# Re-ordering the last graph layer, the diagonal adds, the degree inverses and the batch hand-over across engines

A Trainium2 kernel in raw Bass, reviewed for correctness before it was run.

## The reference

~~~python
import numpy as np
import jax
import jax.numpy as jnp
def _softmax(x, axis=-1):
    return jax.nn.softmax(x, axis=axis)
def _gelu(x):
    return jax.nn.gelu(x, approximate=True)
def _silu(x):
    return jax.nn.silu(x)
def _sigmoid(x):
    return jax.nn.sigmoid(x)
def _layernorm(x, axis=-1, eps=1e-05):
    m = jnp.mean(x, axis=axis, keepdims=True)
    v = jnp.var(x, axis=axis, keepdims=True)
    return (x - m) / jnp.sqrt(v + eps)
def _scatter_add(tgt, idx, src, axis=0):
    return tgt.at[idx].add(src)
def _segment_sum(src, seg, n):
    return jax.ops.segment_sum(src, seg, n)
kernel_name = 'mk_adj_resnorm_d4_adj_r2_cd297c'
def setup_inputs(seed: int=0):
    np.random.seed(seed)
    _w = jnp.asarray
    def _rec_inputs():
        import jax
        import jax.numpy as jnp
        _gk = jax.random.key(seed)
        x = -0.000929 + 1 * jax.random.normal(jax.random.fold_in(_gk, 1), (8, 2048, 64), jnp.float32)
        _w = (1.0 + jnp.arange(2048, dtype=jnp.float32)) ** (-0.5)
        _w = _w / _w.mean()
        _pij = jnp.clip(0.0078125 * _w[:, None] * _w[None, :], 0.0, 1.0)
        _a = jax.random.uniform(jax.random.fold_in(_gk, 2), (8, 2048, 2048)) < _pij
        _a = jnp.logical_or(_a, jnp.eye(2048, dtype=bool))
        _af = _a.astype(jnp.float32)
        _af = _af * jax.random.uniform(jax.random.fold_in(_gk, 3), (8, 2048, 2048), jnp.float32, 0.05, 1)
        adj = _af
        _nm = jnp.ones((8, 2048), dtype=bool)
        nodemask = jnp.where(_nm, 1.0, 0.0).astype(jnp.float32)
        return (x, adj, nodemask)
    x, adj, nodemask = _rec_inputs()
    def _L0_gnn_setup():
        import jax, jax.numpy as jnp
        import numpy as np
        B, N, C, R = (4, 2048, 64, 16)
        EPS = 1e-12
        key = jax.random.key(seed)
        k_x, k_w, k_u = jax.random.split(key, 3)
        x = jax.random.normal(k_x, (B, N, C), dtype=jnp.float32)
        W = jax.random.uniform(k_w, (B, N, N), dtype=jnp.float32)
        U = 0.01 * jax.random.normal(k_u, (N, R), dtype=jnp.float32)
        w_scale = jnp.asarray(1.0, dtype=jnp.float32)
        return {'x': x, 'W': W, 'U': U, 'w_scale': w_scale}
    _L0_gnn_all = _L0_gnn_setup()
    _L0_gnn_in = {k: v for k, v in _L0_gnn_all.items() if k in ('U', 'w_scale')}
    del _L0_gnn_all
    def _L1_gnn_setup():
        import jax, jax.numpy as jnp
        import numpy as np
        NORM = 1.0
        def _glorot(key, shape):
            fan_in, fan_out = shape
            lim = float(np.sqrt(6.0 / (fan_in + fan_out)))
            return jax.random.uniform(key, shape, jnp.float32, -lim, lim)
        def _gcn_layer(h, adj, W, b):
            msg = h @ W + b
            agg = jnp.einsum('bij,bjd->bid', adj, msg) / NORM
            return jax.nn.relu(agg)
        key = jax.random.key(seed)
        ks = jax.random.split(key, 12)
        B, N = (8, 1024)
        latent, hidden, out_dim = (64, 128, 64)
        inp = {'latent_features': jax.random.normal(ks[0], (B, N, latent), jnp.float32), 'adjacency_matrix': jax.random.uniform(ks[1], (B, N, N), jnp.float32), 'node_mask': jnp.ones((B, N, 1), jnp.float32), 'W0': _glorot(ks[2], (latent, hidden)), 'b0': jnp.zeros((hidden,), jnp.float32), 'W1': _glorot(ks[3], (hidden, hidden)), 'b1': jnp.zeros((hidden,), jnp.float32), 'W2': _glorot(ks[4], (hidden, hidden)), 'b2': jnp.zeros((hidden,), jnp.float32), 'Wout': _glorot(ks[5], (hidden, out_dim)), 'bout': jnp.zeros((out_dim,), jnp.float32)}
        return inp
    _L1_gnn_all = _L1_gnn_setup()
    _L1_gnn_in = {k: v for k, v in _L1_gnn_all.items() if k in ('W0', 'b0', 'W1', 'b1', 'W2', 'b2', 'Wout', 'bout')}
    del _L1_gnn_all
    def _L2_gnn_setup():
        import jax, jax.numpy as jnp
        import numpy as np
        from math import sqrt
        B, N, C_IN, C_OUT = (4, 2048, 64, 64)
        key = jax.random.key(seed)
        k1, k2, k3, k4 = jax.random.split(key, 4)
        X = jax.random.normal(k1, (B, N, C_IN), dtype=jnp.float32)
        A = jax.random.uniform(k2, (B, N, N), dtype=jnp.float32)
        std = sqrt(2.0 / C_IN)
        W_neighbors = jax.random.normal(k3, (C_IN, C_OUT), dtype=jnp.float32) * std
        W_self = jax.random.normal(k4, (C_IN, C_OUT), dtype=jnp.float32) * std
        bias = jnp.zeros((1, C_OUT), dtype=jnp.float32)
        return {'X': X, 'A': A, 'W_neighbors': W_neighbors, 'W_self': W_self, 'bias': bias}
    _L2_gnn_all = _L2_gnn_setup()
    _L2_gnn_in = {k: v for k, v in _L2_gnn_all.items() if k in ('W_neighbors', 'W_self', 'bias')}
    del _L2_gnn_all
    def _L3_gnn_setup():
        import jax, jax.numpy as jnp
        import numpy as np
        B, N, F, U = (16, 1024, 64, 64)
        key = jax.random.key(seed)
        k1, k2, k3 = jax.random.split(key, 3)
        node_features = jax.random.normal(k1, (B, N, F), dtype=jnp.float32)
        adjacency_matrix = (jax.random.uniform(k2, (B, N, N)) < 0.01).astype(jnp.float32)
        kernel = jax.random.normal(k3, (F, U), dtype=jnp.float32) * (1.0 / np.sqrt(F))
        return {'node_features': node_features, 'adjacency_matrix': adjacency_matrix, 'kernel': kernel}
    _L3_gnn_all = _L3_gnn_setup()
    _L3_gnn_in = {k: v for k, v in _L3_gnn_all.items() if k in ('kernel',)}
    del _L3_gnn_all
    return {'x': x, 'adj': adj, 'nodemask': nodemask, 'L0_gnn_U': _L0_gnn_in['U'], 'L0_gnn_w_scale': _L0_gnn_in['w_scale'], 'L1_gnn_W0': _L1_gnn_in['W0'], 'L1_gnn_b0': _L1_gnn_in['b0'], 'L1_gnn_W1': _L1_gnn_in['W1'], 'L1_gnn_b1': _L1_gnn_in['b1'], 'L1_gnn_W2': _L1_gnn_in['W2'], 'L1_gnn_b2': _L1_gnn_in['b2'], 'L1_gnn_Wout': _L1_gnn_in['Wout'], 'L1_gnn_bout': _L1_gnn_in['bout'], 'L2_gnn_W_neighbors': _L2_gnn_in['W_neighbors'], 'L2_gnn_W_self': _L2_gnn_in['W_self'], 'L2_gnn_bias': _L2_gnn_in['bias'], 'L3_gnn_kernel': _L3_gnn_in['kernel']}
def reference(x, adj, nodemask, L0_gnn_U, L0_gnn_w_scale, L1_gnn_W0, L1_gnn_b0, L1_gnn_W1, L1_gnn_b1, L1_gnn_W2, L1_gnn_b2, L1_gnn_Wout, L1_gnn_bout, L2_gnn_W_neighbors, L2_gnn_W_self, L2_gnn_bias, L3_gnn_kernel):
    import jax
    import jax.numpy as jnp
    def _L0_gnn_ref(x, W, U, w_scale):
        import jax, jax.numpy as jnp
        import numpy as np
        B, N, C, R = (4, 2048, 64, 16)
        EPS = 1e-12
        Ws = 0.5 * (W + jnp.swapaxes(W, -1, -2))
        A = jax.nn.sigmoid(U @ U.T)
        K = Ws * A[None, :, :]
        deg = jnp.maximum(K.sum(axis=-1), EPS)
        d = jax.lax.rsqrt(deg)
        K = K * d[:, :, None] * d[:, None, :]
        return w_scale * jnp.einsum('bnm,bmc->bnc', K, x)
    def _L1_gnn_ref(latent_features, adjacency_matrix, node_mask, W0, b0, W1, b1, W2, b2, Wout, bout):
        import jax, jax.numpy as jnp
        import numpy as np
        NORM = 1.0
        def _glorot(key, shape):
            fan_in, fan_out = shape
            lim = float(np.sqrt(6.0 / (fan_in + fan_out)))
            return jax.random.uniform(key, shape, jnp.float32, -lim, lim)
        def _gcn_layer(h, adj, W, b):
            msg = h @ W + b
            agg = jnp.einsum('bij,bjd->bid', adj, msg) / NORM
            return jax.nn.relu(agg)
        h = _gcn_layer(latent_features, adjacency_matrix, W0, b0)
        h = _gcn_layer(h, adjacency_matrix, W1, b1)
        h = _gcn_layer(h, adjacency_matrix, W2, b2)
        return (h @ Wout + bout) * node_mask
    def _L2_gnn_ref(X, A, W_neighbors, W_self, bias):
        import jax, jax.numpy as jnp
        import numpy as np
        from math import sqrt
        B, N, C_IN, C_OUT = (4, 2048, 64, 64)
        deg = jnp.sum(A, axis=1)[..., None]
        inv_deg = jnp.where(deg != 0, 1.0 / deg, 0.0)
        message = jnp.einsum('bij,bjc->bic', A, X) * inv_deg
        out = message @ W_neighbors + X @ W_self + bias
        return out
    def _L3_gnn_ref(node_features, adjacency_matrix, kernel):
        import jax, jax.numpy as jnp
        import numpy as np
        B, N, F, U = (16, 1024, 64, 64)
        n = adjacency_matrix.shape[-1]
        adj = adjacency_matrix + jnp.eye(n, dtype=adjacency_matrix.dtype)
        row_sum = jnp.sum(adj, axis=-1)
        d_inv_sqrt = jnp.where(row_sum > 0, row_sum ** (-0.5), 0.0)
        norm_adj = d_inv_sqrt[:, :, None] * adj * d_inv_sqrt[:, None, :]
        transformed = jnp.einsum('bnf,fu->bnu', node_features, kernel)
        out = jnp.einsum('bnm,bmu->bnu', norm_adj, transformed)
        return jax.nn.relu(out)
    x = _layernorm(x + _L0_gnn_ref(x, adj, L0_gnn_U, L0_gnn_w_scale), axis=-1)
    x = _layernorm(x + _L1_gnn_ref(x, adj, nodemask[..., None], L1_gnn_W0, L1_gnn_b0, L1_gnn_W1, L1_gnn_b1, L1_gnn_W2, L1_gnn_b2, L1_gnn_Wout, L1_gnn_bout), axis=-1)
    x = _layernorm(x + _L2_gnn_ref(x, adj, L2_gnn_W_neighbors, L2_gnn_W_self, L2_gnn_bias), axis=-1)
    x = _layernorm(x + _L3_gnn_ref(x, adj, L3_gnn_kernel), axis=-1)
    return x
_drawn_inputs = setup_inputs
def setup_inputs(seed=0):
    import zlib
    import numpy as np
    out = dict(_drawn_inputs(seed))
    spreads = {'L1_gnn_b0': (0.0, 0.1),
     'L1_gnn_b1': (0.0, 0.1),
     'L1_gnn_b2': (0.0, 0.8),
     'L1_gnn_bout': (0.0, 2.0),
     'L2_gnn_bias': (0.0, 0.1)}
    factors = {'L0_gnn_U': 64.0}
    for name, (base, spread) in spreads.items():
        noise = np.random.default_rng([zlib.crc32(name.encode()), seed]).standard_normal(out[name].shape)
        drawn = base * np.exp(spread * noise) if base else spread * noise
        out[name] = jnp.asarray(drawn.astype(out[name].dtype))
    for name, factor in factors.items():
        out[name] = (out[name] * factor).astype(out[name].dtype)
    return out
~~~

## The kernel before

This version passed the check below.

Parts that the change does not touch are left out, as marked.

~~~python
from contextlib import ExitStack
import numpy as np
import concourse.bass as bass
from concourse import mybir
def adjacency_stack_kernel(
    nc: bass.Bass,
    x: bass.AP,
    adj: bass.AP,
    nodemask: bass.AP,
    U: bass.AP,
    w_scale: bass.AP,
    W0: bass.AP,
    b0: bass.AP,
    W1: bass.AP,
    b1: bass.AP,
    W2: bass.AP,
    b2: bass.AP,
    Wout: bass.AP,
    bout: bass.AP,
    W_neighbors: bass.AP,
    W_self: bass.AP,
    bias: bass.AP,
    W_l3: bass.AP,
    out: bass.AP,
):
# ... lines 26 to 28 left out
    ALU = mybir.AluOpType
    ACT = mybir.ActivationFunctionType
    X = mybir.AxisListType.X
    B, N, C = x.shape
    HID = W1.shape[0]
    R = U.shape[1]
    P = 128
    T = N // P
    G = 4
    NG = T // G
    GN = G * P
    SLOTS = 4
    T_LOADS = T // SLOTS
    K_LOADS = (T - SLOTS) // SLOTS
    LOADS = T_LOADS + K_LOADS
    HI_SLOTS, LO_SLOTS = 4, 3
    TILES = NG * T // 2
    LO_CUT = 352
    MSG_AFTER = [[None, None, None, 2], [TILES // 2 + 2, TILES // 2 + 6, 2, 4]]
    DMA = 16
    POOL_COLS = [704] + [1216] * (T - 1)
    ACT_COLS = 9
    OUT_AFTER, SUM_AFTER, VAR_AFTER, POWER_AFTER, NORM_AFTER = (18, 20), (21, 25), (22, 26), (23, 27), (24, 28)
    MASK_AFTER, X1M_AFTER = 10, 14
    DEG_EPS = 1e-12
    LN_EPS = 1e-5
    HALF = N // 2
    assert P == 2 * C and HID == P and T == 16 and NG == 4
    with ExitStack() as ctx:
        def sb(name, shape, dt=fp32):
            return ctx.enter_context(nc.sbuf_tensor(name, shape, dt))
        def sem(name):
            return ctx.enter_context(nc.semaphore(name))
        adjT = sb("adjT", [P, T, N])
        rows_at = nc.sbuf_base
        rows = sb("rows", [P, SLOTS, N])
        work_at = nc.sbuf_base
        work = sb("work", [P, 3, N])
        assert work_at == rows_at + SLOTS * N * 4
        adj_hi = nc.alloc_sbuf_tensor_at("adj_hi", [P, HI_SLOTS, 2, GN], fp32r, offset=rows_at)
# ... lines 69 to 81 left out
        wks = sb("wks", [P, C])
        ident = sb("ident", [P, P])
        b0b = sb("b0b", [P, HID])
        b1b = sb("b1b", [P, HID])
# ... lines 86 to 91 left out
        rowpart = sb("rowpart", [P, 2, T])
        rowsum = sb("rowsum", [P, T])
        colsum = sb("colsum", [P, T])
        kpart = sb("kpart", [P, T, 2])
        deg = sb("deg", [P, T])
        dl0 = sb("dl0", [P, T])
        dw = sb("dw", [P, T])
        invdeg = sb("invdeg", [P, T])
        dinv = sb("dinv", [P, T])
        tiny = sb("tiny", [P, 3, T])
        stats = sb("stats", [P, G, 6])
        moments = sb("moments", [P, G, 2])
# ... lines 104 to 123 left out
        ps = ctx.enter_context(nc.psum_tensor("ps", [P, 8, 512], fp32))
# ... lines 125 to 217 left out
        def _(sp):
            sp.dma_start(u_nat, U.rearrange("(t p) r -> p t r", p=P)).then_inc(u_loaded, DMA)
            def load_T(b, I):
                if I >= SLOTS:
                    sp.wait_ge(row_flipped, b * 2 * T + 2 * (I - SLOTS + 1))
                    sp.wait_ge(row_summed, b * 2 * T + 2 * (I - SLOTS + 1))
                sp.dma_start(rows[:, I % SLOTS, :], rows_of(b, I)).then_inc(row_loaded[I % SLOTS], DMA)
            def load_K(b, J, src):
                sp.wait_ge(pool_added, b * T + (T - SLOTS - J))
                sp.wait_ge(dve_added, b * T + (T - SLOTS - J))
                sp.wait_ge(half_summed, b * T + (T - SLOTS - J))
                sp.dma_start(rows[:, J % SLOTS, :], src).then_inc(row_loaded[J % SLOTS], DMA)
            def store(b, g):
                sp.wait_ge(x_ready, b * X_ALL + (X_L3 + g + 1))
# ... lines 232 to 253 left out
            def batch(b, last, after=B):
# ... lines 255 to 257 left out
                if not last:
                    sp.wait_ge(acc_done, b * ACC_ALL + (ACC_C + NG))
                    for I in (1, 2, 0):
                        load_T(b + 1, I)
# ... lines 262 to 279 left out
        def _(pe):
# ... lines 281 to 289 left out
            pe.wait_ge(u_ready, 2 * NG)
            def flip_row(b, I):
                pe.wait_ge(row_loaded[I % SLOTS], T_loaded(b, I))
                for h in range(2):
                    if I >= 1:
                        pe.wait_ge(adjT_ready, b * 2 * T + (2 * (I - 1) + h + 1))
                    for j in range(T // 2):
                        last = pe.transpose(ps[:, 4 + 2 * h + j // G, (j % G) * P:(j % G + 1) * P],
# ... lines 298 to 320 left out
            def narrow_product(feats, g, bank):
                for k in range(0, T, 2):
                    last = narrow(bank, g, feats, k)
                last.then_inc(acc_done, 1)
            def post(ready, value, lhs, rhs, bank, at=0):
                pe.wait_ge(ready, value)
# ... lines 327 to 329 left out
            def batch(b, is_last):
                def product(i, half):
# ... lines 332 to 337 left out
                    if half == 1:
                        last.then_inc(k_used, 1)
                pe.wait_ge(adjT_ready, b * 2 * T + 2 * T)
                for i in range(T):
                    J = T - 1 - i
# ... lines 343 to 354 left out
                for half in range(2):
# ... lines 356 to 359 left out
                    last.then_inc(post_done, 2)
                def first_two(ready, base, feats, tail):
                    for q in range(NG):
                        pe.wait_ge(ready, base + (q + 1))
                        for g in range(2):
                            for k in range(q * G, (q + 1) * G, 2):
                                last = narrow(g, g, feats, k)
                            if q == NG - 1:
                                last.then_inc(acc_done, 1)
                            if q == 0 and g == 0:
                                tail()
# ... lines 371 to 391 left out
                for k in range(0, T, 2):
                    last = narrow(3, 3, xa, k)
                    if k + 2 == T // 2:
                        hidden(2)
                        message(0, 0, w1)
                        message(0, 1, w1)
                last.then_inc(acc_done, 1)
                message(0, 2, w1)
                for layer in range(2):
                    for n in range(TILES):
                        if n < T and n % 4 == 0:
                            pe.wait_ge(msg_ready, b * 2 * NG + (layer * NG + n // 4 + 1))
                        wide_piece(b, layer, n)
                        if layer == 0 and n == 0:
                            hidden(3)
                        for m, g in behind(MSG_AFTER, layer, n):
                            message(m, g, (w1, w2)[m])
                        if layer == 1 and n in OUT_AFTER:
                            out_layer(pe, b, OUT_AFTER.index(n))
                out_layer(pe, b, 2)
                first_two(x_ready, b * X_ALL + X_L1, xa, lambda: out_layer(pe, b, 3))
                for v in range(2):
                    for u in range(v * G, (v + 1) * G):
                        last = pe.transpose(ps[:, 6 + v, (u % G) * P:(u % G + 1) * P],
                                            xa[:, 2 * u:2 * u + 2, :].rearrange("p t c -> p (t c)"), ident[:, :])
                    last.then_inc(xT_done, 1)
                def post_L2(g):
                    if g >= 2:
                        pe.wait_ge(post_read, b * X_ALL + (X_L2 + g - 1))
                    pe.wait_ge(xT_ready, b * 2 + (g // 2 + 1))
                    for v in range(G // 2):
                        pe.matmul(ps[:, 4 + g % 2, (G + 2 * v) * C:(G + 2 * v + 2) * C],
                                  xT[:, g * G // 2 + v, :], wss[:, :], start=True, stop=True)
                    post(agg_ready, b * AGG_ALL + (AGG_L2 + g + 1), lambda c: agg[:, g % 2, c * P:(c + 1) * P],
                         wns[:, :], 4 + g % 2).then_inc(post_done, 1)
                narrow_product(xa, 2, 2)
                post_L2(0)
                post_L2(1)
                for k in range(0, T, 2):
                    last = narrow(3, 3, xa, k)
                    if k == G:
                        post_L2(2)
                last.then_inc(acc_done, 1)
                def post_L3(g):
                    if g >= 1:
                        pe.wait_ge(post_read, b * X_ALL + (X_L3 + g))
                    post(agg_ready, b * AGG_ALL + (AGG_L3 + g + 1), lambda c: agg[:, g % 2, c * P:(c + 1) * P],
                         wks[:, :], 3).then_inc(post_done, 1)
                for g in range(NG):
                    pe.wait_ge(eye_added, b * NG + (g + 1))
                    for k in range(0, T, 2):
                        if g == 0 and k % G == 0:
                            pe.wait_ge(ys_ready, b * NG + (k // G + 1))
                        last = narrow(g % 3, g, ys, k)
                        if k + 2 == T:
                            last.then_inc(acc_done, 1)
                        if g == 0 and k + 2 == G:
                            post_L2(3)
                        if g >= 1 and k % 4 == 2 and not is_last:
                            flip_row(b + 1, (g - 1) * G + k // 4)
                    if g >= 1:
                        post_L3(g - 1)
                for c in range(G):
                    if not is_last:
                        flip_row(b + 1, (NG - 1) * G + c)
                    if c == 0:
                        post_L3(NG - 1)
            def out_layer(pe, b, g):
                if g >= 2:
                    pe.wait_ge(post_read, b * X_ALL + (X_L1 + g - 1))
                post(h_ready, b * 3 * NG + (2 * NG + g + 1), lambda c: hT[:, (g * G + c) * P:(g * G + c + 1) * P],
                     wout[:, :], 4 + g % 2).then_inc(post_done, 1)
            for I in range(T):
                flip_row(0, I)
            pe.wait_ge(const_loaded, CONSTS * DMA)
            with pe.Fori(0, B - 1) as b:
                batch(b, False)
            batch(B - 1, True)
        @block.scalar
        def _(act):
            for side, dst in enumerate((ustat, umov)):
                for q in range(NG):
                    act.wait_ge(u_flipped, side * NG + q + 1)
                    act.activation(dst[:, q * GN:(q + 1) * GN], ps[:, side * NG + q, 0:GN // 2].bitcast(bf16),
                                   ACT.Copy).then_inc(u_ready, 1)
            def keep_row(b, I):
                for h in range(2):
                    act.wait_ge(row_flipped, b * 2 * T + (2 * I + h + 1))
                    act.activation(adjT[:, h * T // 2:(h + 1) * T // 2, I * P:(I + 1) * P],
                                   ps[:, 4 + 2 * h:6 + 2 * h, :].rearrange("p a (j n) -> p (a j) n", n=P),
                                   ACT.Copy).then_inc(adjT_ready, 1)
            def batch(b, is_last):
                def scale_features(i):
                    J = T - 1 - i
# ... lines 486 to 491 left out
                for i in range(T):
                    for h in range(2):
                        if i >= 1 and h == 1:
                            scale_features(i - 1)
                        act.wait_ge(logits_done, b * 2 * T + (2 * i + h + 1))
                        act.activation(ps[:, 4 + 2 * h:6 + 2 * h, :], ps[:, 4 + 2 * h:6 + 2 * h, :],
                                       ACT.Sigmoid).then_inc(sigmoid_done, 1)
                    J = T - 1 - i
                    act.wait_ge(row_loaded[J % SLOTS], K_loaded(b, J))
                    if i == 0:
                        act.wait_ge(dve_added, b * T + 1)
                    act.activation(ps[:, 2:4, :].rearrange("p a n -> p (a n)"), rows[:, J % SLOTS, HALF:N], ACT.Copy,
                                   accum_out=rowpart[:, 1, J:J + 1]).then_inc(half_summed, 1)
                    act.wait_ge(half_summed, b * T + (i + 1))
# ... lines 506 to 509 left out
                def keep_agg(acc, g, bank):
                    act.wait_ge(acc_done, b * ACC_ALL + (acc + g + 1))
                    act.activation(agg[:, g % 2, :], ps[:, bank, :], ACT.Copy).then_inc(agg_ready, 1)
                def relu(src, g):
                    act.activation(hT[:, g * GN:(g + 1) * GN], ps[:, src, :], ACT.Relu).then_inc(h_ready, 1)
                def sum_columns(lo, hi):
                    for j in range(lo, hi):
                        act.activation(adj_hi[:, 0:2, :, :].rearrange("p s a n -> p (s a n)"), adjT[:, j, :], ACT.Copy,
                                       accum_out=colsum[:, j:j + 1]).then_inc(columns_summed, 1)
                        act.wait_ge(columns_summed, b * ACT_COLS + (j + 1))
                sum_columns(0, 6)
                keep_agg(ACC_A, 0, 0)
# ... lines 522 to 527 left out
                def round_adj(layer, n):
                    free = hi_free(b, layer, n)
                    if free is not None:
                        act.wait_ge(tile_used, free)
                    act.activation(adj_hi[:, n % HI_SLOTS, :, :], piece(n), ACT.Copy).then_inc(hi_ready, 1)
# ... lines 533 to 538 left out
                def relu_wide(acc, g):
                    act.wait_ge(acc_done, b * ACC_ALL + (acc + g + 1))
                    relu(g, g)
                for n in range(2):
# ... lines 543 to 549 left out
                keep_agg(ACC_A, 3, 3)
                for layer, acc in enumerate((ACC_B, ACC_C)):
                    for n in range(HI_SLOTS if layer == 0 else 0, TILES):
                        round_adj(layer, n)
                        if layer == 0 and n == HI_SLOTS:
                            round_msg(0, 2)
                            act.wait_ge(hidden_done, b * NG + NG)
                            relu(5, 3)
                        if layer == 1 and n in (1, 3):
                            relu_wide(ACC_B, 2 + n // 2)
                        if n in (T + 1, T + 3):
# ... lines 561 to 564 left out
                relu_wide(ACC_C, 3)
                keep_agg(ACC_L2, 0, 0)
                keep_agg(ACC_L2, 1, 1)
                for v in range(2):
                    act.wait_ge(xT_done, b * 2 + (v + 1))
                    act.activation(xT[:, v * G:(v + 1) * G, :], ps[:, 6 + v, :].rearrange("p (u n) -> p u n", n=P),
                                   ACT.Copy).then_inc(xT_ready, 1)
                for g in range(2, NG):
                    act.wait_ge(post_done, b * X_ALL + (X_L2 + g - 1))
                    keep_agg(ACC_L2, g, g)
                for g in range(NG):
                    if g >= 2:
                        act.wait_ge(post_done, b * X_ALL + (X_L3 + g - 1))
                    keep_agg(ACC_L3, g, g % 3)
                    if not is_last:
                        for I in range(g * G, (g + 1) * G):
                            keep_row(b + 1, I)
            for I in range(T):
                keep_row(0, I)
            with act.Fori(0, B - 1) as b:
                batch(b, False)
            batch(B - 1, True)
        @block.vector
        def _(dve):
            steps = [0]
            def link(instruction):
                steps[0] += 1
                instruction.then_inc(dve_step, 1)
# ... lines 593 to 599 left out
            for part in (1, 2, 3):
                for side, nat in enumerate((ustat_nat, umov_nat)):
                    for s in range(8):
                        if parts[side][s] == part:
                            link(dve.tensor_copy(nat[:, :, s, :], src))
                if part < 3:
                    s = parts[0].index(part)
                    link(dve.tensor_sub(u_rest, src, ustat_nat[:, :, s, :]))
                    src = u_rest
            dve.memset(neghalf[:, :], -0.5).then_inc(u_split, 1)
            restart()
            def sum_row(b, I):
                dve.wait_ge(row_loaded[I % SLOTS], T_loaded(b, I))
                dve.reduce_sum(rowpart[:, 0, I:I + 1], rows[:, I % SLOTS, 0:HALF], X).then_inc(row_summed, 2)
            def over(stat):
                return stat.unsqueeze(2).to_broadcast([P, G, C])
# ... lines 616 to 618 left out
            def variance(y):
                for c in range(G):
                    last = dve.bn_stats(stats[:, c, :], y[:, c, :])
                link(last)
                for c in range(G):
                    last = dve.bn_aggr(moments[:, c, :], stats[:, c, :])
                link(last)
                dve.tensor_scalar(var[:, :], moments[:, :, 1], LN_EPS, None, ALU.add).then_inc(var_ready, 1)
            def normalise(b, base, g, dst, yv):
                y = yv[g % 2]
                dve.wait_ge(rstd_ready, b * X_ALL + (base + g + 1))
                for c in range(G):
                    last = dve.tensor_scalar(dst[:, g * G + c, :], y[:, c, :], moments[:, c, 0:1], rstd[:, c:c + 1],
                                             ALU.subtract, ALU.mult)
                last.then_inc(x_ready, 1)
                dve.wait_ge(x_ready, b * X_ALL + (base + g + 1))
            def batch(b, is_last):
                def add_row(i):
                    J = T - 1 - i
                    if i == 0:
                        dve.wait_ge(adjT_ready, b * 2 * T + 2 * T)
                    if i >= 3:
                        dve.wait_ge(k_used, b * T + (i - 2))
                    dve.wait_ge(row_loaded[J % SLOTS], K_loaded(b, J))
                    cut = POOL_COLS[i]
                    dve.tensor_add(work[:, i % 3, cut:N], rows[:, J % SLOTS, cut:N],
                                   adjT[:, J, cut:N]).then_inc(dve_added, 1)
                add_row(0)
                for i in range(T):
                    J = T - 1 - i
                    if i + 1 < T:
                        add_row(i + 1)
                    dve.wait_ge(pool_added, b * T + (i + 1))
                    dve.wait_ge(dve_added, b * T + (i + 1))
                    for h in range(2):
                        dve.wait_ge(sigmoid_done, b * 2 * T + (2 * i + h + 1))
                        part = work[:, i % 3, h * HALF:(h + 1) * HALF]
                        dve.scalar_tensor_tensor(part, ps[:, 4 + 2 * h:6 + 2 * h, :].rearrange("p a n -> p (a n)"),
                                                 0.5, part, ALU.mult, ALU.mult,
                                                 accum_out=kpart[:, J, h:h + 1]).then_inc(k_ready, 1)
                    dve.wait_ge(k_ready, b * 2 * T + (2 * i + 2))
                    dve.tensor_scalar(deg[:, J:J + 1], kpart[:, J, 0:1], kpart[:, J, 1:2], DEG_EPS,
                                      ALU.add, ALU.max).then_inc(deg_ready, 1)
                dve.wait_ge(d_ready, b * T + T)
                dve.wait_ge(const_loaded, CONSTS * DMA)
                dve.wait_ge(half_summed, b * T + T)
                link(dve.tensor_add(rowsum[:, :], rowpart[:, 0, :], rowpart[:, 1, :]))
                link(dve.tensor_scalar(dw[:, :], dl0[:, :], wsc[:, :], None, ALU.mult))
                def result(base, g, bank):
                    dve.wait_ge(post_done, b * X_ALL + (base + g + 1))
                    return ps[:, bank, 0:G * C].rearrange("p (t c) -> p t c", c=C)
                def seen(base, g):
                    dve.wait_ge(post_read, b * X_ALL + (base + g + 1))
                def grp(a, g):
                    return a[:, g * G:(g + 1) * G]
                for g in range(NG):
                    dve.wait_ge(post_done, b * X_ALL + (X_L0 + g + 1))
                    r = ps[:, 2 + g // 2, :].rearrange("p (t o c) -> p t o c", o=2, c=C)[:, :, g % 2, :]
                    dve.tensor_mul(yv[g % 2], r, over(grp(dw, g))).then_inc(post_read, 1)
                    seen(X_L0, g)
                    link(dve.tensor_add(yv[g % 2], yv[g % 2], xa[:, g * G:(g + 1) * G, :]))
                    layer_norm(b, X_L0, g, xa)
                def diag_of(g):
                    if g >= 2:
                        dve.wait_ge(hidden_done, b * NG + (g - 1))
                    dve.tensor_mul(diag[:, g % 2, :].rearrange("p (t n) -> p t n", n=P),
                                   ident[:, :].unsqueeze(1).to_broadcast([P, G, P]),
                                   grp(rowsum, g).unsqueeze(2).to_broadcast([P, G, P])).then_inc(diag_ready, 1)
                def sum_columns(lo, hi):
                    for j in range(lo, hi):
                        last = dve.reduce_sum(colsum[:, j:j + 1], adjT[:, j, :], X)
                    return last
                def keep_message(layer, g, biases):
# ... lines 692 to 697 left out
                def rest_of_adj(layer, n):
                    dve.wait_ge(hi_ready, b * 2 * TILES + (layer * TILES + n + 1))
                    free = lo_free(b, layer, n)
                    if free is not None:
                        dve.wait_ge(tile_used, free)
                    dve.tensor_sub(adj_lo[:, n % LO_SLOTS, :, 0:LO_CUT], piece(n)[:, :, 0:LO_CUT],
                                   adj_hi[:, n % HI_SLOTS, :, 0:LO_CUT].bitcast(fp32)).then_inc(lo_dve_ready, 1)
                diag_of(0)
                diag_of(1)
                sum_columns(ACT_COLS, T - 3)
                diag_of(2)
                diag_of(3)
                link(sum_columns(T - 3, T))
                dve.wait_ge(columns_summed, (b + 1) * ACT_COLS)
                zero, safe, keep = tiny[:, 0, :], tiny[:, 1, :], tiny[:, 2, :]
                link(dve.tensor_scalar(zero, colsum[:, :], 0.0, None, ALU.is_equal))
                link(dve.tensor_add(safe, colsum[:, :], zero))
                link(dve.reciprocal(safe, safe))
                link(dve.tensor_scalar(keep, zero, -1.0, 1.0, ALU.mult, ALU.add))
                link(dve.tensor_mul(invdeg[:, :], safe, keep))
                link(dve.tensor_scalar(safe, rowsum[:, :], 1.0, None, ALU.add))
                link(dve.tensor_scalar(keep, safe, 0.0, None, ALU.is_gt))
                dve.tensor_scalar(safe, safe, 1e-37, None, ALU.max).then_inc(rowsum_ready, 1)
                dve.wait_ge(dinv_ready, b + 1)
                dve.tensor_mul(dinv[:, :], dinv[:, :], keep).then_inc(dinv_set, 1)
                dve.wait_ge(dinv_set, b + 1)
                rest_of_adj(0, 0)
                rest_of_adj(0, 1)
                keep_message(0, 0, b1b)
                keep_message(0, 1, b1b)
                rest_of_adj(0, 2)
                keep_message(0, 2, b1b)
                for layer in range(2):
                    for n in range(LO_SLOTS if layer == 0 else 0, TILES):
                        rest_of_adj(layer, n)
                        for m, g in behind(later(MSG_AFTER, 3), layer, n):
                            keep_message(m, g, (b1b, b2b)[m])
                        if layer == 1 and n in SUM_AFTER:
                            sum_L1(b, SUM_AFTER.index(n), result, seen, grp)
                        if layer == 1 and n in VAR_AFTER:
                            variance(yv_L1[VAR_AFTER.index(n)])
                        if layer == 1 and n in NORM_AFTER:
                            normalise(b, X_L1, NORM_AFTER.index(n), xa, yv_L1)
                post_L1(b, 2, result, seen, grp)
                post_L1(b, 3, result, seen, grp)
                for g in range(NG):
                    r = result(X_L2, g, 4 + g % 2)
                    link(dve.tensor_mul(yv[g % 2], r, over(grp(invdeg, g))))
                    dve.tensor_add(yv[g % 2], yv[g % 2], ps[:, 4 + g % 2, G * C:2 * G * C]
                                   .rearrange("p (t c) -> p t c", c=C)).then_inc(post_read, 1)
                    seen(X_L2, g)
                    dve.wait_ge(x2b_ready, b * NG + (g + 1))
                    link(dve.tensor_add(yv[g % 2], yv[g % 2], x2b[:, g * G:(g + 1) * G, :]))
                    layer_norm(b, X_L2, g, xb)
                for g in range(NG):
                    if g >= 1 and not is_last:
                        for I in range((g - 1) * G, g * G):
                            sum_row(b + 1, I)
                    if g == 0:
                        continue
                    post_L3(b, g - 1, result, seen, grp)
                if not is_last:
                    sum_row(b + 1, (NG - 1) * G)
                post_L3(b, NG - 1, result, seen, grp)
                if not is_last:
                    for I in range((NG - 1) * G + 1, T):
                        sum_row(b + 1, I)
                restart()
            def sum_L1(b, g, result, seen, grp):
                mask_b = mask[:, b, :] if isinstance(b, int) else \
                    mask[:, bass.ds(b, 1), :].rearrange("p a t -> p (a t)")
                r = result(X_L1, g, 4 + g % 2)
                dve.tensor_mul(yv_L1[g % 2], r, over(grp(mask_b, g))).then_inc(post_read, 1)
                seen(X_L1, g)
                dve.wait_ge(x1m_ready, b * NG + (g + 1))
                link(dve.tensor_add(yv_L1[g % 2], yv_L1[g % 2], x1m[:, g * G:(g + 1) * G, :]))
            def post_L1(b, g, result, seen, grp):
                sum_L1(b, g, result, seen, grp)
                layer_norm(b, X_L1, g, xa, yv_L1)
            def post_L3(b, g, result, seen, grp):
                r = result(X_L3, g, 3)
                dve.tensor_mul(yv[g % 2], r, over(grp(dinv, g))).then_inc(post_read, 1)
                seen(X_L3, g)
                link(dve.scalar_tensor_tensor(yv[g % 2], yv[g % 2], 0.0, xb[:, g * G:(g + 1) * G, :], ALU.max, ALU.add))
                layer_norm(b, X_L3, g, xb)
            for I in range(T):
                sum_row(0, I)
            with dve.Fori(0, B - 1) as b:
                batch(b, False)
            batch(B - 1, True)
        @block.gpsimd
        def _(pool):
            pool.memset(wss[:, :], 0.0).then_inc(wss_cleared, 1)
            pool.memset(ident[:, :], 0.0).then_inc(ident_step, 1)
            pool.wait_ge(ident_step, 1)
            pool.affine_select(out=ident[:, :], in_=ident[:, :], compare_op=ALU.not_equal, fill=1.0, base=0,
                               pattern=[[-1, P]], channel_multiplier=1).then_inc(ident_step, 1)
            pool.wait_ge(ident_step, 2)
            pool.tensor_copy(ident_b, ident[:, :]).then_inc(ident_step, 1)
            def power(dst, base, cols, done):
                pool.tensor_tensor(dst, base, neghalf[:, 0:cols], ALU.pow).then_inc(done, 1)
            def batch(b, is_last):
                def add_row(i):
                    J = T - 1 - i
                    if i >= 3:
                        pool.wait_ge(k_used, b * T + (i - 2))
                    pool.wait_ge(row_loaded[J % SLOTS], K_loaded(b, J))
                    cut = POOL_COLS[i]
                    pool.tensor_add(work[:, i % 3, 0:cut], rows[:, J % SLOTS, 0:cut],
                                    adjT[:, J, 0:cut]).then_inc(pool_added, 1)
                pool.wait_ge(adjT_ready, b * 2 * T + 2 * T)
                add_row(0)
                add_row(1)
                for i in range(T):
                    J = T - 1 - i
                    pool.wait_ge(deg_ready, b * T + (i + 1))
                    power(dl0[:, J:J + 1], deg[:, J:J + 1], 1, d_ready)
                    if i + 2 < T:
                        add_row(i + 2)
                def norm(base, g):
                    pool.wait_ge(var_ready, b * X_ALL + (base + g + 1))
                    power(rstd[:, :], var[:, :], G, rstd_ready)
                def add_bias(g):
                    pool.wait_ge(x_ready, b * X_ALL + (X_L1 + g + 1))
                    pool.tensor_add(x2b[:, g * G:(g + 1) * G, :], xa[:, g * G:(g + 1) * G, :],
                                    biasb[:, :].unsqueeze(1).to_broadcast([P, G, C])).then_inc(x2b_ready, 1)
                for g in range(NG):
                    norm(X_L0, g)
                pool.wait_ge(rowsum_ready, b + 1)
                power(dinv[:, :], tiny[:, 1, :], T, dinv_ready)
                def rest_of_msg(layer, g):
                    pool.wait_ge(msg_hi_ready, b * 2 * NG + (layer * NG + g + 1))
                    pool.tensor_sub(msg_lo[:, g * G:(g + 1) * G, :].rearrange("p t d -> p (t d)"), msg[:, g % 2, :],
                                    msg_hi[:, g * G:(g + 1) * G, :].rearrange("p t d -> p (t d)").bitcast(fp32))\
                        .then_inc(msg_ready, 1)
                def rest_of_adj(layer, n):
                    pool.wait_ge(hi_ready, b * 2 * TILES + (layer * TILES + n + 1))
                    free = lo_free(b, layer, n)
                    if free is not None:
                        pool.wait_ge(tile_used, free)
                    pool.tensor_sub(adj_lo[:, n % LO_SLOTS, :, LO_CUT:GN], piece(n)[:, :, LO_CUT:GN],
                                    adj_hi[:, n % HI_SLOTS, :, LO_CUT:GN].bitcast(fp32)).then_inc(lo_pool_ready, 1)
                mask_b = mask[:, b, :] if isinstance(b, int) else \
                    mask[:, bass.ds(b, 1), :].rearrange("p a t -> p (a t)")
                def grp(a, g):
                    return a[:, g * G:(g + 1) * G]
                for n in range(2):
# ... lines 845 to 847 left out
                for layer in range(2):
                    for n in range(0 if layer else 2, TILES):
                        rest_of_adj(layer, n)
                        if layer == 0 and n == HI_SLOTS:
                            rest_of_msg(0, 2)
                        for m, g in behind(later(MSG_AFTER, 5), layer, n):
                            rest_of_msg(m, g)
                        g = n - MASK_AFTER
                        if layer == 1 and 0 <= g < NG:
                            pool.wait_ge(msg_ready, b * 2 * NG + 2 * NG)
                            pool.tensor_mul(grp(x1m, g), boutb[:, :].unsqueeze(1).to_broadcast([P, G, C]),
                                            grp(mask_b, g).unsqueeze(2).to_broadcast([P, G, C]))\
                                .then_inc(bout_masked, 1)
                        g = n - X1M_AFTER
                        if layer == 1 and 0 <= g < NG:
                            pool.wait_ge(bout_masked, b * NG + (g + 1))
                            pool.tensor_add(grp(x1m, g), grp(x1m, g), grp(xa, g)).then_inc(x1m_ready, 1)
                        if layer == 1 and n in POWER_AFTER:
                            norm(X_L1, POWER_AFTER.index(n))
                for g in range(2, NG):
                    norm(X_L1, g)
                    add_bias(g - 2)
                for g in range(2, NG):
                    add_bias(g)
                for g in range(NG):
                    norm(X_L2, g)
                    if g == 0:
                        pool.wait_ge(dinv_set, b + 1)
                    pool.wait_ge(x_ready, b * X_ALL + (X_L2 + g + 1))
                    pool.tensor_mul(ys[:, g * G:(g + 1) * G, :], xb[:, g * G:(g + 1) * G, :],
                                    dinv[:, g * G:(g + 1) * G].unsqueeze(2).to_broadcast([P, G, C]))\
                        .then_inc(ys_ready, 1)
                    pool.wait_ge(acc_done, b * ACC_ALL + (ACC_L2 + g + 1))
                    for k in range(g * G, (g + 1) * G):
                        block_kk = adjT_flat[:, k * (N + P):k * (N + P) + P]
                        last = pool.tensor_add(block_kk, block_kk, ident[:, :])
                    last.then_inc(eye_added, 1)
                for g in range(NG):
                    norm(X_L3, g)
            pool.wait_ge(u_split, 1)
            with pool.Fori(0, B - 1) as b:
                batch(b, False)
            batch(B - 1, True)
CONSTS = 8 + 3 + 4 + 2 + 1
_INS = ['x', 'adj', 'nodemask', 'L0_gnn_U', 'L0_gnn_w_scale', 'L1_gnn_W0', 'L1_gnn_b0', 'L1_gnn_W1', 'L1_gnn_b1',
        'L1_gnn_W2', 'L1_gnn_b2', 'L1_gnn_Wout', 'L1_gnn_bout', 'L2_gnn_W_neighbors', 'L2_gnn_W_self',
        'L2_gnn_bias', 'L3_gnn_kernel']
def kernel(**inputs):
    import concourse.bacc as _bacc
# ... lines 897 to 899 left out
    for name in _INS:
# ... lines 901 to 906 left out
        args.append(nc.dram_tensor(f"in_{name}", a.shape, mybir.dt.from_np(a.dtype), kind="ExternalInput").ap())
    shape = inputs['x'].shape
    args.append(nc.dram_tensor("out_x", shape, mybir.dt.float32, kind="ExternalOutput").ap())
# ... lines 910 to 913 left out
~~~

## The change

The change shortens the critical path at the seams of each batch. Pool and VectorE begin the first row of the next batch once fourteen of the sixteen transposed blocks are in place. VectorE adds the following row between the two halves of the current one. In the last layer, groups 0 and 1 accumulate together as each `ys` group arrives, with diagonal adds issued ahead of need. The next batch's transposes and row sums are spread around the post products, and the degree inverses move into slack inside the wide layers.

~~~diff
--- before.py
+++ after.py
@@ -45,12 +45,14 @@
     TILES = NG * T // 2
     LO_CUT = 352
     MSG_AFTER = [[None, None, None, 2], [TILES // 2 + 2, TILES // 2 + 6, 2, 4]]
     DMA = 16
-    POOL_COLS = [704] + [1216] * (T - 1)
+    EARLY = T - 2
+    POOL_COLS = [1216] * T
     ACT_COLS = 9
     OUT_AFTER, SUM_AFTER, VAR_AFTER, POWER_AFTER, NORM_AFTER = (18, 20), (21, 25), (22, 26), (23, 27), (24, 28)
     MASK_AFTER, X1M_AFTER = 10, 14
+    L3_POST_AFTER = [(2, 4), (2, 12), (3, 8)]
     DEG_EPS = 1e-12
     LN_EPS = 1e-5
     HALF = N // 2
     assert P == 2 * C and HID == P and T == 16 and NG == 4
@@ -436,26 +438,24 @@
                     if g >= 1:
                         pe.wait_ge(post_read, b * X_ALL + (X_L3 + g))
                     post(agg_ready, b * AGG_ALL + (AGG_L3 + g + 1), lambda c: agg[:, g % 2, c * P:(c + 1) * P],
                          wks[:, :], 3).then_inc(post_done, 1)
-                for g in range(NG):
+                pe.wait_ge(eye_added, b * NG + 2)
+                first_two(ys_ready, b * NG, ys, lambda: post_L2(3))
+                for g in range(2, NG):
                     pe.wait_ge(eye_added, b * NG + (g + 1))
                     for k in range(0, T, 2):
-                        if g == 0 and k % G == 0:
-                            pe.wait_ge(ys_ready, b * NG + (k // G + 1))
                         last = narrow(g % 3, g, ys, k)
                         if k + 2 == T:
                             last.then_inc(acc_done, 1)
-                        if g == 0 and k + 2 == G:
-                            post_L2(3)
-                        if g >= 1 and k % 4 == 2 and not is_last:
-                            flip_row(b + 1, (g - 1) * G + k // 4)
-                    if g >= 1:
-                        post_L3(g - 1)
-                for c in range(G):
+                        if k % 4 == 2 and not is_last:
+                            flip_row(b + 1, (g - 2) * G + k // 4)
+                        if (g, k) in L3_POST_AFTER:
+                            post_L3(L3_POST_AFTER.index((g, k)))
+                for I in range(T // 2, T):
                     if not is_last:
-                        flip_row(b + 1, (NG - 1) * G + c)
-                    if c == 0:
+                        flip_row(b + 1, I)
+                    if I == T // 2:
                         post_L3(NG - 1)
             def out_layer(pe, b, g):
                 if g >= 2:
                     pe.wait_ge(post_read, b * X_ALL + (X_L1 + g - 1))
@@ -576,9 +576,9 @@
                     if g >= 2:
                         act.wait_ge(post_done, b * X_ALL + (X_L3 + g - 1))
                     keep_agg(ACC_L3, g, g % 3)
                     if not is_last:
-                        for I in range(g * G, (g + 1) * G):
+                        for I in ((), range(0, G), range(G, 2 * G), range(2 * G, T))[g]:
                             keep_row(b + 1, I)
             for I in range(T):
                 keep_row(0, I)
             with act.Fori(0, B - 1) as b:
@@ -634,24 +634,28 @@
                 dve.wait_ge(x_ready, b * X_ALL + (base + g + 1))
             def batch(b, is_last):
                 def add_row(i):
                     J = T - 1 - i
-                    if i == 0:
-                        dve.wait_ge(adjT_ready, b * 2 * T + 2 * T)
                     if i >= 3:
                         dve.wait_ge(k_used, b * T + (i - 2))
                     dve.wait_ge(row_loaded[J % SLOTS], K_loaded(b, J))
                     cut = POOL_COLS[i]
+                    if i == 0:
+                        dve.wait_ge(adjT_ready, b * 2 * T + EARLY * 2)
+                        dve.tensor_add(work[:, 0, cut:EARLY * P], rows[:, J % SLOTS, cut:EARLY * P],
+                                       adjT[:, J, cut:EARLY * P])
+                        cut = EARLY * P
+                        dve.wait_ge(adjT_ready, b * 2 * T + 2 * T)
                     dve.tensor_add(work[:, i % 3, cut:N], rows[:, J % SLOTS, cut:N],
                                    adjT[:, J, cut:N]).then_inc(dve_added, 1)
                 add_row(0)
                 for i in range(T):
                     J = T - 1 - i
-                    if i + 1 < T:
-                        add_row(i + 1)
                     dve.wait_ge(pool_added, b * T + (i + 1))
                     dve.wait_ge(dve_added, b * T + (i + 1))
                     for h in range(2):
+                        if h == 1 and i + 1 < T:
+                            add_row(i + 1)
                         dve.wait_ge(sigmoid_done, b * 2 * T + (2 * i + h + 1))
                         part = work[:, i % 3, h * HALF:(h + 1) * HALF]
                         dve.scalar_tensor_tensor(part, ps[:, 4 + 2 * h:6 + 2 * h, :].rearrange("p a n -> p (a n)"),
                                                  0.5, part, ALU.mult, ALU.mult,
@@ -707,21 +711,20 @@
                 sum_columns(ACT_COLS, T - 3)
                 diag_of(2)
                 diag_of(3)
                 link(sum_columns(T - 3, T))
-                dve.wait_ge(columns_summed, (b + 1) * ACT_COLS)
                 zero, safe, keep = tiny[:, 0, :], tiny[:, 1, :], tiny[:, 2, :]
-                link(dve.tensor_scalar(zero, colsum[:, :], 0.0, None, ALU.is_equal))
-                link(dve.tensor_add(safe, colsum[:, :], zero))
-                link(dve.reciprocal(safe, safe))
-                link(dve.tensor_scalar(keep, zero, -1.0, 1.0, ALU.mult, ALU.add))
-                link(dve.tensor_mul(invdeg[:, :], safe, keep))
-                link(dve.tensor_scalar(safe, rowsum[:, :], 1.0, None, ALU.add))
-                link(dve.tensor_scalar(keep, safe, 0.0, None, ALU.is_gt))
-                dve.tensor_scalar(safe, safe, 1e-37, None, ALU.max).then_inc(rowsum_ready, 1)
-                dve.wait_ge(dinv_ready, b + 1)
-                dve.tensor_mul(dinv[:, :], dinv[:, :], keep).then_inc(dinv_set, 1)
-                dve.wait_ge(dinv_set, b + 1)
+                def invert_columns():
+                    dve.wait_ge(columns_summed, (b + 1) * ACT_COLS)
+                    link(dve.tensor_scalar(zero, colsum[:, :], 0.0, None, ALU.is_equal))
+                    link(dve.tensor_add(safe, colsum[:, :], zero))
+                    link(dve.reciprocal(safe, safe))
+                    link(dve.tensor_scalar(keep, zero, -1.0, 1.0, ALU.mult, ALU.add))
+                    link(dve.tensor_mul(invdeg[:, :], safe, keep))
+                def guard_rows():
+                    link(dve.tensor_scalar(safe, rowsum[:, :], 1.0, None, ALU.add))
+                    link(dve.tensor_scalar(keep, safe, 0.0, None, ALU.is_gt))
+                    dve.tensor_scalar(safe, safe, 1e-37, None, ALU.max).then_inc(rowsum_ready, 1)
                 rest_of_adj(0, 0)
                 rest_of_adj(0, 1)
                 keep_message(0, 0, b1b)
                 keep_message(0, 1, b1b)
@@ -729,8 +732,12 @@
                 keep_message(0, 2, b1b)
                 for layer in range(2):
                     for n in range(LO_SLOTS if layer == 0 else 0, TILES):
                         rest_of_adj(layer, n)
+                        if layer == 0 and n == 9:
+                            invert_columns()
+                        if layer == 0 and n == 13:
+                            guard_rows()
                         for m, g in behind(later(MSG_AFTER, 3), layer, n):
                             keep_message(m, g, (b1b, b2b)[m])
                         if layer == 1 and n in SUM_AFTER:
                             sum_L1(b, SUM_AFTER.index(n), result, seen, grp)
@@ -739,8 +746,10 @@
                         if layer == 1 and n in NORM_AFTER:
                             normalise(b, X_L1, NORM_AFTER.index(n), xa, yv_L1)
                 post_L1(b, 2, result, seen, grp)
                 post_L1(b, 3, result, seen, grp)
+                dve.wait_ge(dinv_ready, b + 1)
+                dve.tensor_mul(dinv[:, :], dinv[:, :], keep).then_inc(dinv_set, 1)
                 for g in range(NG):
                     r = result(X_L2, g, 4 + g % 2)
                     link(dve.tensor_mul(yv[g % 2], r, over(grp(invdeg, g))))
                     dve.tensor_add(yv[g % 2], yv[g % 2], ps[:, 4 + g % 2, G * C:2 * G * C]
@@ -748,20 +757,15 @@
                     seen(X_L2, g)
                     dve.wait_ge(x2b_ready, b * NG + (g + 1))
                     link(dve.tensor_add(yv[g % 2], yv[g % 2], x2b[:, g * G:(g + 1) * G, :]))
                     layer_norm(b, X_L2, g, xb)
-                for g in range(NG):
-                    if g >= 1 and not is_last:
-                        for I in range((g - 1) * G, g * G):
+                for g, some in enumerate((range(0, G), range(G, G + 1), range(G + 1, 2 * G), range(2 * G, 2 * G + 1))):
+                    if not is_last:
+                        for I in some:
                             sum_row(b + 1, I)
-                    if g == 0:
-                        continue
-                    post_L3(b, g - 1, result, seen, grp)
+                    post_L3(b, g, result, seen, grp)
                 if not is_last:
-                    sum_row(b + 1, (NG - 1) * G)
-                post_L3(b, NG - 1, result, seen, grp)
-                if not is_last:
-                    for I in range((NG - 1) * G + 1, T):
+                    for I in range(2 * G + 1, T):
                         sum_row(b + 1, I)
                 restart()
             def sum_L1(b, g, result, seen, grp):
                 mask_b = mask[:, b, :] if isinstance(b, int) else \
@@ -804,10 +808,11 @@
                     pool.wait_ge(row_loaded[J % SLOTS], K_loaded(b, J))
                     cut = POOL_COLS[i]
                     pool.tensor_add(work[:, i % 3, 0:cut], rows[:, J % SLOTS, 0:cut],
                                     adjT[:, J, 0:cut]).then_inc(pool_added, 1)
+                pool.wait_ge(adjT_ready, b * 2 * T + EARLY * 2)
+                add_row(0)
                 pool.wait_ge(adjT_ready, b * 2 * T + 2 * T)
-                add_row(0)
                 add_row(1)
                 for i in range(T):
                     J = T - 1 - i
                     pool.wait_ge(deg_ready, b * T + (i + 1))
@@ -822,10 +827,8 @@
                     pool.tensor_add(x2b[:, g * G:(g + 1) * G, :], xa[:, g * G:(g + 1) * G, :],
                                     biasb[:, :].unsqueeze(1).to_broadcast([P, G, C])).then_inc(x2b_ready, 1)
                 for g in range(NG):
                     norm(X_L0, g)
-                pool.wait_ge(rowsum_ready, b + 1)
-                power(dinv[:, :], tiny[:, 1, :], T, dinv_ready)
                 def rest_of_msg(layer, g):
                     pool.wait_ge(msg_hi_ready, b * 2 * NG + (layer * NG + g + 1))
                     pool.tensor_sub(msg_lo[:, g * G:(g + 1) * G, :].rearrange("p t d -> p (t d)"), msg[:, g % 2, :],
                                     msg_hi[:, g * G:(g + 1) * G, :].rearrange("p t d -> p (t d)").bitcast(fp32))\
@@ -868,21 +871,28 @@
                     norm(X_L1, g)
                     add_bias(g - 2)
                 for g in range(2, NG):
                     add_bias(g)
+                pool.wait_ge(rowsum_ready, b + 1)
+                power(dinv[:, :], tiny[:, 1, :], T, dinv_ready)
+                def add_eye(g):
+                    pool.wait_ge(acc_done, b * ACC_ALL + (ACC_L2 + g + 1))
+                    for k in range(g * G, (g + 1) * G):
+                        block_kk = adjT_flat[:, k * (N + P):k * (N + P) + P]
+                        last = pool.tensor_add(block_kk, block_kk, ident[:, :])
+                    last.then_inc(eye_added, 1)
+                add_eye(0)
+                add_eye(1)
                 for g in range(NG):
                     norm(X_L2, g)
                     if g == 0:
                         pool.wait_ge(dinv_set, b + 1)
                     pool.wait_ge(x_ready, b * X_ALL + (X_L2 + g + 1))
                     pool.tensor_mul(ys[:, g * G:(g + 1) * G, :], xb[:, g * G:(g + 1) * G, :],
                                     dinv[:, g * G:(g + 1) * G].unsqueeze(2).to_broadcast([P, G, C]))\
                         .then_inc(ys_ready, 1)
-                    pool.wait_ge(acc_done, b * ACC_ALL + (ACC_L2 + g + 1))
-                    for k in range(g * G, (g + 1) * G):
-                        block_kk = adjT_flat[:, k * (N + P):k * (N + P) + P]
-                        last = pool.tensor_add(block_kk, block_kk, ident[:, :])
-                    last.then_inc(eye_added, 1)
+                add_eye(2)
+                add_eye(3)
                 for g in range(NG):
                     norm(X_L3, g)
             pool.wait_ge(u_split, 1)
             with pool.Fori(0, B - 1) as b:
~~~

## The check

The check is the build for the chip, then a run in the instruction-level simulator with its race detector on. The run must end, and the outputs must be finite and agree with the reference within bounds. The ways it can end:

A. it passes
B. a data race: two accesses to the same memory (SBUF, PSUM or DRAM) that nothing orders, a PSUM bank conflict among them
C. a semaphore race: a wait that different increments can meet, or an increment or clear that is not ordered with a wait and can change what the wait sees
D. deadlock or hang: instructions wait on each other for ever, whether the build finds the cycle, the simulator stops, or the run times out
E. NaN or inf turns up in an output or on the way
F. wrong values: finite, but they differ from the reference by more than the check allows
G. a read of memory that was never written or still holds another tile's data, or an access out of bounds
H. the build refuses the kernel: no space, an operand or instruction that the hardware rules do not allow, or a check of the builder such as low-precision accumulation
I. the chip stops the program with an error

## The review, before the run

**Early first row.** `keep_row` writes column block `I` of `adjT` and increments `adjT_ready` twice, so 28 means columns 0..1791 are complete.
- Pool reads 0..1215 and VectorE reads 1216..1791. The rest, 1792..2047, waits for 32. Nothing unwritten or in flight is read, and the three pieces cover the row.
- Only the second VectorE add increments `dve_added`. The engine completes in order, as `link(last)` already relies on, so `load_K` and ACT's `dve_added` wait keep their meaning.

**Reuse of `work` for the next batch.** It may share bytes with last-layer buffers, so this needed a path.
- Value 28 needs `flip_row(13)`, which follows `post_L3(NG - 1)` on PE. ACT is then past every `keep_agg`.
- `add_row(0)` also waits for row 15. Its load needs `row_summed` 24, that is `sum_row` 11, which now follows the last `post_L3` on VectorE. Pool's wider 1216 columns therefore cannot meet a live `yv`. This is stronger than before.

**`add_row(i + 1)` between the halves.** It waits for `k_used` i−1, the product of row i−2, whose inputs were ready an iteration earlier. Slots `i % 3` and `(i + 1) % 3` differ. First-half `k_ready` now depends on less.

**Last-layer PSUM.**
- Banks 0 and 1 were released by the `agg_ready` waits in `post_L2(0)` and `post_L2(1)`, and bank 2 by `post_L2(2)`.
- Group 3 reuses bank 0 after `post_L3(0)` at (2,4), which waited for ACT's copy.
- Bank 3 is guarded by `post_read`.
- Transposes enter banks 4–7 after `first_two` has waited for four `ys_ready`, so VectorE has finished reading bank 5.

**`agg`.** Group 2 waits for post 0 and group 3 for post 1. `post_L2(3)` precedes `acc_done` for groups 0 and 1.

**`adjT` overwritten.**
- Rows 0–3 are kept after `acc_done` +2, rows 4–7 after +3, rows 8–15 after +4. Every column group is finished before its overwrite.
- `add_eye(0)` and `add_eye(1)` touch columns below 1024 after that layer-2 group's product. Groups 2 and 3 read other columns.

**Deadlock trace.**
- PE order is flip 0, post 0, flips 1–2, post 1, flips 3–5, post 2, flips 6–8, post 3, flips 9–15.
- VectorE order is sums 0–3, post 0, sum 4, post 1, sums 5–7, post 2, sum 8, post 3, sums 9–15.
- Post 1 needs sums to 3, post 2 needs sum 4, post 3 needs sum 7. Load 8 needs flip 4 and sum 4. Load 12 needs flip 8 and sum 8. Load 13 needs sum 9, after post 3.
- ACT's `keep_agg(2)` needs flip 3, which precedes post 2. `keep_agg(3)` needs flip 7, which precedes post 3.
- Each output store becomes possible no later relative to the loads than before, so an interleaved SP queue should hold.
- The `eye_added` wait of 2 precedes `post_L2(3)` but needs only `acc_done` of layer 2 and the `dinv` power.

**Moved degree work.**
- `invert_columns` (n = 9) and `guard_rows` (n = 13) share `safe` and `keep`, but run in order with links. `keep` then survives until the `dinv` multiply.
- Pool's power follows `rowsum_ready`, and VectorE waits for `dinv_ready` before the multiply. Pool waits for `dinv_set`.
- VectorE's dropped `dinv_set` wait is covered by later links before `post_L3`.
- Pool no longer waits for `rowsum_ready` before `adj_lo` and `msg_lo`. `hi_ready` follows `keep_agg(ACC_A, 0, 0)`, hence all layer-0 `x_ready`.

**Counts and numerics.** Each semaphore gets the same increments per batch. Accumulation order within each group is unchanged.

**Least trusted:** that removed Pool wait, together with the `work` hand-over, because the aliases and the SP order are not fully visible.

Chances: A 86%, B 6%, C 1%, D 4%, E 0.5%, F 1.5%, G 0.5%, H 0.4%, I 0.1%.
Forecast: A.

## The result

The version passed the check.

## Which parts matter

Each of these was run through the same check:

- the change without its part at lines 638 to 650 (from `if i == 0:`) of the kernel before: failed with a data race ("RaceCondition: Single-core race (core 0) / WRITE(work) without proper synchronization with prior op WRITE(work) which is DVE instruction #37, but this WRITE is only synchronized with DVE instructions through #36. / Prior Instruction I-5346 : DVE TensorTensor wait:S[row_loaded2]>=R[DVE_tmp_5341] out=[dt.float32@work_set+3264:[[6144, 128], [1, 832]]] in=[dt.float32@rows_set+5312:[[8192, 128], [1, 832]], dt.float32@adjT_set+29888:[[32768, 128], [1, 832]]] op=AluOpType.add  update:S[dve_added]++1")
- the change without its part at lines 654 to 733 (from `dve.wait_ge(sigmoid_done, b * 2 * T + (2 * i + h + 1))`) of the kernel before: deadlocked ("DeadlockException: Deadlock detected! / simulate(): machine quiescent with 20 timeline(s) still parked — deadlock: /   core 0 I-147: parked on SemWait { wait: SyncWait { sync_type: semaphore, id: 119, ant_name: Some("dve_added"), wait_mode: sem_ge_reg, wait_value: None, wait_reg: Some("SP_tmp_143") }, receive_overhead_ns: 0 }")
- the change without its part at lines 826 to 884 (from `pool.wait_ge(rowsum_ready, b + 1)`) of the kernel before: deadlocked ("DeadlockException: Deadlock detected! / simulate(): machine quiescent with 8 timeline(s) still parked — deadlock: /   core 0 I-4392: parked on SemWait { wait: SyncWait { sync_type: semaphore, id: 137, ant_name: Some("tile_used"), wait_mode: sem_ge_reg, wait_value: None, wait_reg: Some("Activation_tmp_4389") }, receive_overhead_ns: 8 }")

## Why

It holds because edits that depend on each other, within VectorE or across engines, were made together. The runs show two such pairings: the first with each of its two sides left out in turn, the second with Pool's side left out.

**`add_row(i + 1)` between the halves.** The change drops the call at the top of VectorE's loop and adds `if h == 1 and i + 1 < T:`.
- With the top call restored, row 1 is added twice in the trip i = 0. Between the two, `dve.wait_ge(dve_added, b * T + (i + 1))` asks only for 1, which covers `add_row(0)`. The detector reported a write of `work` against an unsynchronised earlier write. Its offsets fit: 3264 = 2048 + 1216 is slot 1 from column 1216, and 29888 = 14·2048 + 1216 is block J = 14.
- With the new call left out, only `add_row(0)` runs on VectorE in a batch. VectorE at i = 1 waits for 2 in `dve_added`, which only its own later code could supply. SP's `load_K` for J = 10 asks for 16 − 4 − 10 = 2. The run parked on `dve_added` through an SP register.

In the passing version each row is added once, and `k_used` frees its slot of three.

**The moved degree work.** `guard_rows` now increments `rowsum_ready` after VectorE's `rest_of_adj(0, 13)`. Pool's `pool.wait_ge(rowsum_ready, b + 1)` moved behind its whole run of `rest_of_adj`.
- With Pool's part left out, Pool waits for `rowsum_ready` ahead of its first `rest_of_adj`, while VectorE's increment lies after tile 13.
- Only four high and three low slots exist, so ACT cannot run that far without `tile_used`. The run parked ACT on `tile_used`. That PE needs Pool's piece before it frees a tile is inferred, since `wide_piece` is left out.

In the passing version Pool's `power` follows `add_bias`, which needs the `x_ready` of `post_L1(b, 3, ...)`. VectorE's `dve.wait_ge(dinv_ready, b + 1)` comes after that call, so no cycle closes.

**Early first row.** `keep_row` gives two increments per row, so `EARLY * 2` = 28 means fourteen rows and columns 0..1791. Pool takes 0..1215, VectorE 1216..1791, and 1792..2047 follows the wait for 32. Only the last piece increments `dve_added`. The race message speaks of being synchronised "through #36", so to the detector a wait on a later VectorE instruction covers earlier ones. A wait of `EARLY` instead of `EARLY * 2` would let unfinished columns be read (not run).

**Last layer.** Groups 0 and 1 wait for `eye_added` 2. Pool's `add_eye(0)` and `add_eye(1)` now stand before `norm(X_L2, g)`, behind the `dinv` power, and wait for layer-2 `acc_done`, so PE's early wait does not hang on later posts. Flips into banks 4–7 begin after `first_two` has waited for four `ys_ready`, hence after VectorE's layer-2 reads. `post_L3` in bank 3 waits for `post_read` from group 1 on. ACT keeps rows 0–3 only after `acc_done` + 2.

**What is not settled.** No run isolates the PE or ACT parts, `POOL_COLS`, the `EARLY` waits or the order of `add_eye`. All three parts left out bundle several edits: the first also takes back VectorE's split of the first row, and the third the new order of the eye adds; the second alone would also leave VectorE's `dinv_ready` wait ahead of Pool's moved `power`. The aliases of `work` and parts of SP's order are left out, so the hand-over to the next batch rests on the pass itself.

## On a chip

The pass says nothing of the time saved. The Trainium skill's page "SBUF — State Buffer" says that a VectorE instruction with two SBUF inputs contends with a GpSimd instruction that reads SBUF, and the two engines' shares of `add_row` are such a pair, so how far they overlap is open on a chip.

## The review in hindsight

The forecast was right. The steps that carried the forecast were the column count for 28 increments, the `k_used` count for the moved `add_row`, and the engine-by-engine order of flips, sums and posts. The claim that only the second VectorE piece need increment `dve_added` agrees with the detector's wording about instructions covered "through" a number.

One question was left unasked: the review named "that removed Pool wait" as least trusted and asked only whether dropping it was safe for memory. It never asked what would happen if the wait stayed. The slot counts give the answer: `guard_rows` stands after tile 13, against four high and three low slots, so a Pool wait ahead of its first tile would stop the pipeline. The run without that part deadlocked, with ACT on `tile_used`. The move was thus a requirement of the other move as well as a risk. The deadlock trace covered the last layer and gave this seam no such count.

## What to carry to other kernels

When a signal moves later on one engine, find every wait for it and check that no waiting engine must first feed the work that now stands before the signal; compare the distance moved with the number of buffer slots. When a call moves inside a loop, count that it still runs exactly once for each row: one too many gave an unsynchronised second write here, one too few a semaphore that stopped short. A wait between two writes on the same engine does not order them if it can be met before the earlier of the two is done.
